# A change to a kernel

A Trainium2 kernel in Tile. Each change is traced through the code before it is run; then its result is given, and at the end why.

## The kernel

This version passes the check below.

~~~python
from contextlib import ExitStack
import concourse.bass as bass
import concourse.tile as tile
from concourse import mybir
from concourse.ap import dram_disjoint_views
from concourse.masks import make_identity, make_upper_triangular
from concourse._compat import with_exitstack
F32 = mybir.dt.float32
I32 = mybir.dt.int32
BF16 = mybir.dt.bfloat16
F32R = mybir.dt.float32r
DRAM = bass.MemoryType.DRAM
AF = mybir.ActivationFunctionType
OP = mybir.AluOpType
AX = mybir.AxisListType
PSUM = bass.MemoryType.PSUM
P = 128
LEAKY_SLOPE = 0.2
LN_EPS = 1e-5
@with_exitstack
def kernel_body(
    ctx: ExitStack,
    tc: tile.TileContext,
    x: bass.AP,
    adj: bass.AP,
    adj_t: bass.AP,
    gnn0_wt: bass.AP,
    gnn0_b: bass.AP,
    gate_w: bass.AP,
    gate_b: bass.AP,
    ffn0_w1: bass.AP,
    ffn0_w2: bass.AP,
    ffn0_w3: bass.AP,
    gnn1_w: bass.AP,
    gnn1_a: bass.AP,
    router_w1: bass.AP,
    router_b1: bass.AP,
    router_w2: bass.AP,
    router_b2: bass.AP,
    ffn1_w1: bass.AP,
    ffn1_b1: bass.AP,
    ffn1_w2: bass.AP,
    ffn1_b2: bass.AP,
    ffn1_w3: bass.AP,
    ffn1_b3: bass.AP,
    out: bass.AP,
):
    nc = tc.nc
    N, D = x.shape
    E0, _, H0 = ffn0_w1.shape
    E1, _, H1 = ffn1_w1.shape
    RH = router_w1.shape[1]
    KD = D // P
    NT = -(-N // P)
    NP = NT * P
    NF = N // P
    BT = 4
    CHUNKS = [list(range(t, min(t + BT, NT))) for t in range(0, NT, BT)]
    GRAPH = [CHUNKS[:3]]
    while sum(map(len, GRAPH)) < len(CHUNKS):
        c = sum(map(len, GRAPH))
        GRAPH.append(CHUNKS[c : c + (2 if len(CHUNKS) - c > 2 else 1)])
    DL = D - 1
    assert RH == P and D == KD * P
    def rows(t):
        return min(P, N - t * P)
    SLOTS0 = (2 * N - E0) // P + E0
    S1 = 2 * P
    SLOTS1 = (2 * N - E1) // S1 + E1
    FAR = 1 << 20
    const = ctx.enter_context(tc.tile_pool(name="const", bufs=1))
    keep = ctx.enter_context(tc.tile_pool(name="keep", bufs=1))
    dram = ctx.enter_context(tc.tile_pool(name="dram", bufs=1, space=DRAM))
    work = ctx.enter_context(tc.tile_pool(name="work", bufs=2))
    ps_mm = ctx.enter_context(tc.tile_pool(name="ps_mm", bufs=4, space=PSUM))
    ps_acc = ctx.enter_context(tc.tile_pool(name="ps_acc", bufs=4, space=PSUM))
    xs = keep.tile([P, NT, D], F32, name="xs")
    hd = dram.tile([NP, D], F32, name="hd")
    lists = [
        dram.tile([E * NP + 2 * P, 3], I32, name=f"list{i}") for i, E in enumerate((E0, E1))
    ]
    views = [dram_disjoint_views(li[:, :], 2 * NT) for li in lists]
    zd = dram.tile([2 * NP, D], F32, name="zd")
    zviews = dram_disjoint_views(zd[:, :], max(SLOTS0, 2 * SLOTS1))
    if NF < NT:
        nc.vector.memset(xs[:, NF, :], 0.0)
        nc.sync.dma_start(xs[: N - NF * P, NF, :], x[NF * P :, :])
    for blk in CHUNKS:
        full = [t for t in blk if t < NF]
        nc.sync.dma_start(
            xs[:, full[0] : full[-1] + 1, :],
            x[full[0] * P : (full[-1] + 1) * P, :].rearrange("(t p) d -> p t d", p=P),
        )
    def row_bc(v, name):
        n = v.shape[0]
        t = const.tile([P, n], F32, name=name)
        nc.scalar.dma_start(t, bass.AP(tensor=v.tensor, offset=v.offset, ap=[[0, P], [1, n]]))
        return t
    def by_chunk(w, name):
        t = const.tile([P, w.shape[0] // P, w.shape[1]], F32, name=name)
        nc.scalar.dma_start(t, w.rearrange("(k p) m -> p k m", p=P))
        return t
    w0t, w0r = by_chunk(gnn0_wt, "w0t"), row_bc(gnn0_wt[DL, :], "w0r")
    w1t, w1r = by_chunk(gnn1_w, "w1t"), row_bc(gnn1_w[DL, :], "w1r")
    gw = by_chunk(gate_w, "gw")
    gb = row_bc(gate_b, "gb")
    a_bc = row_bc(gnn1_a[D:], "a_bc")
    rw1 = by_chunk(router_w1, "rw1")
    rb1 = const.tile([P, 1], F32, name="rb1")
    nc.scalar.dma_start(rb1, router_b1.rearrange("(p o) -> p o", o=1))
    rw2 = const.tile([P, E1], F32, name="rw2")
    nc.scalar.dma_start(rw2, router_w2)
    rb2 = row_bc(router_b2, "rb2")
    ident = const.tile([P, P], F32, name="ident")
    make_identity(nc, ident)
    half = const.tile([P, BT], F32, name="half")
    nc.vector.memset(half, -0.5)
    ones = const.tile([P, P], F32, name="ones")
    nc.vector.memset(ones, 1.0)
    ones_h = const.tile([P, P], BF16, name="ones_h")
    nc.vector.memset(ones_h, 1.0)
    before_h = const.tile([P, P], BF16, name="before_h")
    make_upper_triangular(nc, before_h, val=1.0, diag=False)
    def iota(name, shape, pattern, base, mult, dtype=F32):
        t = const.tile(shape, dtype, name=name)
        nc.gpsimd.iota(t, pattern=pattern, base=base, channel_multiplier=mult,
                       allow_small_or_imprecise_dtypes=True)
        return t
    rev = iota("rev", [P, BT, E0], [[0, BT], [-1, E0]], E0, 0)
    start_e = iota("start_e", [P, BT, E0], [[0, BT], [NP, E0]], 0, 0)
    def slot_numbers(name, size, back):
        t = const.tile([P, 4], F32, name=name)
        nc.gpsimd.iota(t[:, 0:2], pattern=[[-back, 2]], base=0, channel_multiplier=1, allow_small_or_imprecise_dtypes=True)
        nc.gpsimd.iota(t[:, 2:3], pattern=[[0, 1]], base=0, channel_multiplier=size, allow_small_or_imprecise_dtypes=True)
        nc.vector.tensor_scalar(t[:, 3:4], t[:, 0:1], float(back), None, op0=OP.is_lt)
        return t
    slot_p = slot_numbers("slot_p", P, 2)
    slot_p1 = slot_numbers("slot_p1", S1, 3)
    where = const.tile([P, NT, 2, 3], I32, name="where")
    nc.gpsimd.iota(where, pattern=[[2 * P, NT], [1, 2], [0, 3]], base=0, channel_multiplier=2)
    nc.gpsimd.iota(where[:, :, :, 1], pattern=[[P, NT], [0, 2]], base=0, channel_multiplier=1)
    where_w = where.bitcast(F32)[:, :, :, 2]
    none = const.tile([P, 1], F32, name="none")
    nc.vector.tensor_scalar(none, slot_p[:, 0:1], float(N - NF * P), None, op0=OP.is_ge)
    some = const.tile([P, 1], F32, name="some")
    nc.vector.tensor_scalar(some, none, -1.0, 1.0, op0=OP.mult, op1=OP.add)
    nc.vector.tensor_scalar(none, none, float(FAR), None, op0=OP.mult)
    with tc.tile_pool(name="init", bufs=1) as init:
        idle = init.tile([P, (E0 * NP + 2 * P) // P, 3], I32, name="idle")
        nc.vector.memset(idle, 0)
        nc.vector.memset(idle[:, :, 0], FAR)
        for li in lists:
            nc.gpsimd.dma_start(li.rearrange("(p c) w -> p c w", p=P), idle[:, : li.shape[0] // P, :])
        zrow = init.tile([2, D], F32, name="zrow")
        nc.vector.memset(zrow, 0.0)
        if N < NP:
            nc.gpsimd.dma_start(zd[2 * N :, :], zrow[: 2 * (NP - N), :])
    def norm(ts):
        n = len(ts)
        st = work.tile([P, BT, 6], F32, name="ln_st")
        mv = work.tile([P, BT, 2], F32, name="ln_mv")
        for i, t in enumerate(ts):
            nc.vector.bn_stats(st[:, i, :], xs[:, t, :])
            nc.vector.bn_aggr(mv[:, i, :], st[:, i, :])
        rstd = work.tile([P, BT], F32, name="ln_rstd")
        nc.vector.tensor_scalar(rstd[:, :n], mv[:, :n, 1], LN_EPS, None, op0=OP.add)
        nc.gpsimd.tensor_tensor(rstd[:, :n], rstd[:, :n], half[:, :n], op=OP.pow)
        nmr = work.tile([P, BT], F32, name="ln_nmr")
        nc.vector.scalar_tensor_tensor(nmr[:, :n], mv[:, :n, 0], -1.0, rstd[:, :n], op0=OP.mult, op1=OP.mult)
        h = work.tile([P, BT, D], F32, name="ln_h")
        for i, t in enumerate(ts):
            nc.scalar.activation(h[:, i, :], xs[:, t, :], AF.Identity, bias=nmr[:, i : i + 1],
                                 scale=rstd[:, i : i + 1])
        return h
    def dispatch(blk, logits, E, rows_of, seen, second_softmax):
        n, t0 = len(blk), blk[0]
        def col(name):
            return work.tile([P, BT], F32, name=name)[:, :n]
        def full(name):
            return work.tile([P, BT, E0], F32, name=name)[:, :n, :E]
        def bc(c):
            return c[:, :, None].to_broadcast([P, n, E])
        rv = rev[:, :n, :E]
        m, s, p = col("t_m"), col("t_s"), full("t_p")
        nc.vector.tensor_reduce(m, logits, AX.X, OP.max)
        nc.vector.tensor_tensor(p, logits, bc(m), op=OP.subtract)
        nc.scalar.activation(p, p, AF.Exp)
        nc.vector.tensor_reduce(s, p, AX.X, OP.add)
        nc.vector.reciprocal(s, s)
        nc.vector.tensor_tensor(p, p, bc(s), op=OP.mult)
        v, hot = [], []
        for i in range(2):
            vi, ki, eq = col(f"t_v{i}"), col(f"t_k{i}"), full(f"t_h{i}")
            nc.vector.tensor_reduce(vi, p, AX.X, OP.max)
            nc.vector.tensor_tensor(eq, p, bc(vi), op=OP.is_equal)
            nc.vector.tensor_tensor(eq, eq, rv, op=OP.mult)
            nc.vector.tensor_reduce(ki, eq, AX.X, OP.max)
            nc.vector.tensor_tensor(eq, rv, bc(ki), op=OP.is_equal)
            if i == 0:
                nc.vector.scalar_tensor_tensor(p, eq, -2.0, p, op0=OP.mult, op1=OP.add)
            v.append(vi)
            hot.append(eq)
        if second_softmax:
            nc.vector.tensor_sub(v[1], v[1], v[0])
            nc.scalar.activation(v[1], v[1], AF.Exp)
            nc.vector.memset(v[0], 1.0)
        nc.vector.tensor_add(s, v[0], v[1])
        nc.vector.reciprocal(s, s)
        for i in range(2):
            nc.vector.tensor_mul(where_w[:, t0 : t0 + n, i], v[i], s)
        took = work.tile([P, BT, E0], BF16, name="t_took")[:, :n, :E]
        nc.vector.tensor_tensor(took, hot[0], hot[1], op=OP.add)
        if blk[-1] >= NF:
            nc.vector.tensor_scalar(took[:, n - 1, :], took[:, n - 1, :], some, None, op0=OP.mult)
        yield
        ps = ps_mm.tile([P, 512], F32, name="mm")
        pos = ps[:, : n * E].rearrange("p (t e) -> p t e", e=E)
        nc.tensor.matmul(pos, ones_h, seen[:, None, :].to_broadcast([P, n, E]), start=True, stop=False)
        for i in range(n - 1):
            nc.tensor.matmul(pos[:, i + 1 :, :], ones_h, took[:, i : i + 1, :].to_broadcast([P, n - 1 - i, E]),
                             start=False, stop=False)
        nc.tensor.matmul(pos, before_h, took, start=False, stop=True)
        at = full("t_at")
        nc.vector.tensor_tensor(at, pos, start_e[:, :n, :E], op=OP.add)
        sums = work.tile([P, E0], BF16, name="t_sums")[:, :E]
        with nc.allow_low_precision("counts up to the number of tiles"):
            nc.vector.tensor_reduce(sums, took.rearrange("p t e -> p e t"), AX.X, OP.add)
        nc.vector.tensor_tensor(seen, seen, sums, op=OP.add)
        idx = work.tile([P, 2, BT], I32, name="t_idx")
        for i in range(2):
            nc.vector.tensor_tensor(hot[i], hot[i], at, op=OP.mult)
            nc.vector.tensor_reduce(v[i], hot[i], AX.X, OP.add)
            if blk[-1] >= NF:
                nc.vector.tensor_scalar(v[i][:, n - 1 :], v[i][:, n - 1 :], none, None, op0=OP.max)
            nc.vector.tensor_copy(idx[:, i, :n], v[i])
        for j in range(n):
            for i in range(2):
                nc.gpsimd.indirect_dma_start(
                    out=rows_of[2 * (t0 + j) + i],
                    out_offset=bass.IndirectOffsetOnAxis(ap=idx[:, i, j : j + 1], axis=0),
                    in_=where[:, t0 + j, i, :], in_offset=None, bounds_check=E * NP - 1, oob_is_err=False,
                )
    def slot_table(E, seen, size, slot_p):
        ps = ps_acc.tile([P, 512], F32, name="acc")
        nc.tensor.matmul(ps[:, :E], ones_h, seen, start=True, stop=True)
        def small(name, w=E, dtype=F32):
            return work.tile([P, w], dtype, name=name, bufs=1)
        end, d = small("s_end"), small("s_d")
        nt = small("s_nt", E, I32)
        nc.vector.tensor_scalar(nt, ps[:, :E], float(size - 1), None, op0=OP.add)
        nc.vector.tensor_scalar(nt, nt, size.bit_length() - 1, None, op0=OP.arith_shift_right)
        nc.vector.tensor_copy(d, nt)
        nc.vector.tensor_tensor_scan(end, ones[:, :E], d, 0.0, op0=OP.mult, op1=OP.add)
        le, hot, es = small("s_le", E + 1), small("s_hot"), small("s_es", 2)
        for i in (1, 0):
            nc.vector.tensor_scalar(le[:, 1:], end, slot_p[:, i : i + 1], None, op0=OP.is_le)
            nc.vector.tensor_reduce(es[:, i : i + 1], le[:, 1:], AX.X, OP.add)
        nc.vector.tensor_scalar(es, es, float(E - 1), None, op0=OP.min)
        nc.vector.memset(le[:, 0:1], 1.0)
        nc.vector.tensor_tensor(hot, le[:, :E], le[:, 1:], op=OP.subtract)
        nc.vector.tensor_tensor(d, end, d, op=OP.subtract)
        nc.vector.scalar_tensor_tensor(d, d, -float(size), start_e[:, 0, :E], op0=OP.mult, op1=OP.add)
        nc.vector.tensor_tensor(hot, hot, d, op=OP.mult)
        at = small("s_at", 1)
        nc.vector.tensor_reduce(at, hot, AX.X, OP.add)
        nc.vector.scalar_tensor_tensor(at, le[:, E:], float(E * NP), at, op0=OP.mult, op1=OP.add)
        out = small("s_out", 3, I32)
        nc.vector.tensor_copy(out[:, 0:1], es[:, 0:1])
        nc.vector.tensor_scalar(out[:, 1:2], at, slot_p[:, 2:3], float(E * NP), op0=OP.add, op1=OP.min)
        nc.vector.tensor_scalar(at, es[:, 0:1], es[:, 1:2], None, op0=OP.not_equal)
        nc.vector.tensor_tensor(out[:, 2:3], at, slot_p[:, 3:4], op=OP.max)
        return out
    def expert(table, s, E):
        return (nc.sync.value_load(table[s : s + 1, 0:1], min_val=0, max_val=E - 1),
                nc.sync.value_load(table[s : s + 1, 2:3], min_val=0, max_val=1))
    def load(tile_, source, which):
        e, new = which
        nc.sync.dma_start(tile_, source(bass.ds(e, 1)), cond=new, bounds_check="skip_entire_dma")
    def places(table, s, E, rows_of, size):
        at = nc.sync.value_load(table[s : s + 1, 1:2], min_val=0, max_val=E * NP)
        who = io.tile([P, size // P, 3], I32, name="who", bufs=10)
        nc.sync.dma_start(who, rows_of[bass.ds(at, size), :].rearrange("(h p) w -> p h w", p=P))
        return who
    def rows_in(who):
        n = who.shape[1]
        xg = io.tile([P, n, D], F32, name="xg")
        for h in range(n):
            nc.gpsimd.indirect_dma_start(
                out=xg[:, h, :], out_offset=None, in_=hd,
                in_offset=bass.IndirectOffsetOnAxis(ap=who[:, h, 1:2], axis=0),
            )
        return xg
    def turned(xg):
        n = xg.shape[1]
        ps = ps_mm.tile([P, KD, n * P], F32, name="mm")
        for h in range(n):
            for k in range(KD):
                nc.tensor.transpose(ps[:, k, h * P : (h + 1) * P], xg[:, h, k:D:KD], ident)
        xT = io.tile([P, KD, n * P], F32, name="xT")
        nc.scalar.copy(xT, ps)
        return xT
    def rows_out(s, who, y):
        n = who.shape[1]
        for h in range(n):
            nc.gpsimd.indirect_dma_start(
                out=zviews[n * s + h], out_offset=bass.IndirectOffsetOnAxis(ap=who[:, h, 0:1], axis=0),
                in_=y[:, h, :], in_offset=None, bounds_check=2 * NP - 1, oob_is_err=False,
            )
    def weight(who, h):
        return who.bitcast(F32)[:, h, 2:3]
    def results(blk, zp):
        n, t0 = len(blk), blk[0]
        z = zp.tile([P, BT, 2, D], F32, name="z")
        nc.sync.dma_start(z[:, :n], zd[2 * t0 * P : 2 * (t0 + n) * P, :].rearrange("(t p k) d -> p t k d", p=P, k=2))
        return z
    def load_mask(adjs, big, block, g, value, op):
        c0, c1 = block[0][0] * P, min((block[-1][-1] + 1) * P, N)
        cols, ce = c1 - c0, -(-(c1 - c0) // 2) * 2
        kr = rows(g[0])
        def tile_of(pool, dtype, name):
            return pool.tile([P, 4 * BT * P], dtype, name=name)[:, : len(g) * ce].rearrange("p (t i) -> p t i", i=ce)
        a = tile_of(adjs, I32, "adj")
        src = adj_t[g[0] * P : g[0] * P + kr * len(g), c0:c1]
        if kr == P:
            nc.sync.dma_start(a[:, :, :cols], src.rearrange("(t p) i -> p t i", p=P))
        else:
            for lo, hi in ((0, kr // 16 * 16), (kr // 16 * 16, kr)):
                nc.sync.dma_start(a[lo:hi, 0, :cols], src[lo:hi, :])
        mask = tile_of(big, F32R, "big")
        nc.vector.tensor_scalar(mask[:kr, :, :cols], a[:kr, :, :cols], value, None, op0=op)
        if ce > cols:
            nc.vector.memset(mask[:kr, :, cols:].bitcast(F32), 0.0)
        return mask
    def extended(w, r, name):
        t = const.tile([P, KD, D + 1], F32, name=name)
        nc.vector.tensor_tensor(t[:, :, :D], w, r[:, None, :].to_broadcast([P, KD, D]), op=OP.subtract)
        nc.vector.memset(t[:, : KD - 1, D:], 0.0)
        nc.vector.tensor_scalar(t[:, KD - 1, D:], slot_p[:, 0:1], float(P - 1), None, op0=OP.is_equal)
        return t
    def graph(name, prepare, value, op, wx, update, after, steps, between=None):
        with ExitStack() as st:
            y = st.enter_context(tc.tile_pool(name=f"y{name}", bufs=1)).tile([P, NT, 2, D], F32R, name=f"y{name}")
            adjs = st.enter_context(tc.tile_pool(name=f"adjs{name}", bufs=3))
            big = st.enter_context(tc.tile_pool(name=f"big{name}", bufs=3))
            tmp = st.enter_context(tc.tile_pool(name=f"tmp{name}", bufs=2))
            def finish(blk, aT):
                n, t0 = len(blk), blk[0]
                for i, t in enumerate(blk):
                    r = rows(t)
                    ps = ps_mm.tile([P, D + 1], F32, name="mm")
                    for k in range(KD):
                        nc.tensor.matmul(ps[:r], aT[:, k, i * P : i * P + r], wx[:, k, :],
                                         start=(k == 0), stop=(k == KD - 1))
                    rden = work.tile([P, 1], F32, name="rden", bufs=4)
                    nc.vector.reciprocal(rden[:r], ps[:r, D:])
                    update(t, r, ps, rden)
                    if i == 1:
                        yield
                yield
                h = norm(blk)
                nc.sync.dma_start(hd[t0 * P : (t0 + n) * P, :].rearrange("(t p) d -> p t d", p=P), h[:, :n, :])
                yield
                hT = tmp.tile([P, KD, BT * P], F32, name="hT", bufs=1)
                for k in range(KD):
                    ps = ps_mm.tile([P, BT * P], F32, name="mm")
                    for i in range(n):
                        nc.tensor.transpose(ps[:, i * P : (i + 1) * P], h[:, i, k * P : (k + 1) * P], ident)
                    nc.scalar.copy(hT[:, k, : n * P], ps[:, : n * P])
                yield
                yield from after(blk, hT)
            post, left = iter(()), 0
            for b, block in enumerate(GRAPH):
                group = max(1, 4 // len(block))
                groups = [list(range(g, min(g + group, NF))) for g in range(0, NF, group)]
                groups += [[NF]] if NF < NT else []
                if b == 0:
                    prepare(y, CHUNKS[0])
                acc = {}
                for c, blk in enumerate(block):
                    pool, nm = (ps_acc, "acc") if c < 2 else (ps_mm, "mm")
                    acc[c] = [pool.tile([P, BT * P], F32, name=nm) for _ in range(KD)]
                for gi, g in enumerate(groups):
                    if b == 0 and g[0] % BT == 0 and g[0] // BT + 1 < len(CHUNKS):
                        prepare(y, CHUNKS[g[0] // BT + 1])
                    mask = load_mask(adjs, big, block, g, value, op)
                    kr = rows(g[0])
                    for c, blk in enumerate(block):
                        i0 = c * BT * P
                        w = min(BT * P, mask.shape[2] - i0)
                        for jj, j in enumerate(g):
                            for k in range(KD):
                                for part in range(2):
                                    nc.tensor.matmul(
                                        acc[c][k][:, :w], y[:kr, j, part, k * P : (k + 1) * P], mask[:kr, jj, i0 : i0 + w],
                                        start=(j == 0 and part == 0), stop=(j == NT - 1 and part == 1),
                                    )
                    for _ in range(-(-left // (len(groups) - gi))):
                        next(post)
                        left -= 1
                assert next(post, None) is None
                parts = []
                for c, blk in enumerate(block):
                    w = min(BT * P, (block[-1][-1] + 1) * P - block[c][0] * P, N - block[c][0] * P)
                    aT = tmp.tile([P, KD, BT * P], F32, name="aT", bufs=3)
                    nc.scalar.copy(aT[:, 0, :w], acc[c][0][:, :w])
                    nc.vector.tensor_copy(aT[:, 1, :w], acc[c][1][:, :w])
                    parts.append((blk, aT))
                post, left = (x for p in parts for x in finish(*p)), steps * len(parts)
                if b == 0 and between:
                    between()
            for _ in post:
                pass
    def choose(n, lhs, rhs, E, bias):
        ps = ps_mm.tile([P, BT * P], F32, name="mm")
        for k, (a, b) in enumerate(zip(lhs, rhs)):
            nc.tensor.matmul(ps[:E, : n * P], a, b[:, : n * P], start=(k == 0), stop=(k == len(lhs) - 1))
        lt = work.tile([E0, BT * P], F32, name="lt")
        nc.scalar.copy(lt[:E, : n * P], ps[:E, : n * P])
        ps = ps_mm.tile([P, BT * P], F32, name="mm")
        for i in range(n):
            nc.tensor.transpose(ps[:, i * E : (i + 1) * E], lt[:E, i * P : (i + 1) * P], ident[:E, :E])
        logits = work.tile([P, BT, E0], F32, name="logits")[:, :n, :E]
        nc.vector.tensor_tensor(logits, ps[:, : n * E].rearrange("p (t e) -> p t e", e=E),
                                bias[:, None, :].to_broadcast([P, n, E]), op=OP.add)
        return logits
    seen0 = keep.tile([P, E0], BF16, name="seen0")
    nc.vector.memset(seen0, 0.0)
    seen1 = keep.tile([P, E1], BF16, name="seen1")
    nc.vector.memset(seen1, 0.0)
    def prepare0(y, g):
        nc.vector.memset(y[:, g[0] : g[-1] + 1, 0, DL:].bitcast(F32), 1.0)
        nc.vector.memset(y[:, g[0] : g[-1] + 1, 1, DL:].bitcast(F32), 0.0)
        h = norm(g)
        for i, t in enumerate(g):
            nc.scalar.copy(y[:, t, 0, :DL], h[:, i, :DL])
            nc.vector.tensor_tensor(y[:, t, 1, :DL], h[:, i, :DL], y[:, t, 0, :DL].bitcast(F32), op=OP.subtract)
    def update0(t, r, ps, rden):
        nc.vector.scalar_tensor_tensor(xs[:r, t, :], ps[:r, :D], rden[:r], xs[:r, t, :], op0=OP.mult, op1=OP.add)
    def after0(blk, hT):
        logits = choose(len(blk), [gw[:, k, :] for k in range(KD)], [hT[:, k, :] for k in range(KD)], E0, gb)
        yield
        yield from dispatch(blk, logits, E0, views[0], seen0, False)
        yield
    wx = {}
    def operands():
        wx[0] = extended(w0t, w0r, "w0x")
        nc.scalar.dma_start(wx[0][DL % P : DL % P + 1, DL // P, :D], gnn0_b.rearrange("(o d) -> o d", o=1))
        wx[1] = extended(w1t, w1r, "w1x")
        t = work.tile([P, BT, D], F32, name="ln_h")
        wa, wr = t[:, :KD, :], t[:, KD : KD + 1, :].rearrange("p o (k m) -> p (o k) m", k=KD)
        nc.vector.tensor_tensor(wa, w1t, a_bc[:, None, :].to_broadcast([P, KD, D]), op=OP.mult)
        wc = const.tile([P, KD], F32, name="wc")
        nc.vector.tensor_reduce(wc, wa, AX.X, OP.add)
        nc.vector.tensor_copy(wr, wc[:, :, None].to_broadcast([P, KD, P]))
        ps = ps_mm.tile([P, KD, P], F32, name="mm")
        for k in range(KD):
            nc.tensor.matmul(ps[:, k, :], wr[:, k, :], ident, start=True, stop=True)
        wa_bc = const.tile([P, D], F32, name="wa_bc")
        nc.scalar.copy(wa_bc, ps.rearrange("p k m -> p (k m)"))
        nshift = const.tile([P, 1], F32, name="nshift")
        nc.scalar.activation(t[:, 0, :], wa_bc, AF.Square, accum_out=nshift)
        root = const.tile([P, 1], F32, name="root")
        nc.vector.memset(root, 0.5)
        nc.gpsimd.tensor_tensor(nshift, nshift, root, op=OP.pow)
        nc.vector.tensor_scalar(nshift, nshift, -1.001 * D ** 0.5, 60.0, op0=OP.mult, op1=OP.add)
        nc.vector.tensor_scalar(nshift, nshift, 0.0, None, op0=OP.min)
        wx["a"], wx["c"] = wa_bc, nshift
    class Later:
        def __init__(self, i):
            self.i = i
        def __getitem__(self, at):
            return wx[self.i][at]
    graph("0", prepare0, 1.0, OP.is_equal, Later(0), update0, after0, 7, operands)
    NC0 = H0 // P
    stage = ctx.enter_context(ExitStack())
    io = stage.enter_context(tc.tile_pool(name="io", bufs=3))
    wts = stage.enter_context(tc.tile_pool(name="wts", bufs=1))
    table0 = slot_table(E0, seen0, P, slot_p)
    w0 = [
        (
            wts.tile([P, KD, H0], F32, name=f"w1_{b}"),
            wts.tile([P, KD, H0], F32, name=f"w2_{b}"),
            wts.tile([P, NC0 // 2, 2, D], F32, name=f"w3_{b}"),
        )
        for b in range(2)
    ]
    WB, BB = 3 * 2 * H1, 3 * 2 * H1 + D
    w1d = dram.tile([E1, P, BB + 2 * 2], F32, name="w1d")
    for i, w in enumerate((ffn1_w1, ffn1_w2, ffn1_w3)):
        nc.scalar.dma_start(w1d[:, :, i * 2 * H1 : (i + 1) * 2 * H1], w.rearrange("e (p k) h -> e p (k h)", k=2))
    nc.scalar.dma_start(w1d[:, :, WB:BB],
                        bass.AP(tensor=ffn1_b3.tensor, offset=ffn1_b3.offset, ap=[[D, E1], [0, P], [1, D]]))
    for i, b in enumerate((ffn1_b1, ffn1_b2)):
        nc.scalar.dma_start(w1d[:, :, BB + 2 * i : BB + 2 * i + 2], b.rearrange("e (p c) -> e p c", c=2))
    def load0_hidden(s, which):
        for i, w in enumerate((ffn0_w1, ffn0_w2)):
            load(w0[s % 2][i], lambda e: w[e].rearrange("o (p k) h -> p (o k) h", k=KD), which)
    def load0_out(s, which):
        load(w0[s % 2][2], lambda e: ffn0_w3[e].rearrange("o (a p b) d -> p (o a) b d", p=P, b=2), which)
    def hidden0(s, xT):
        ps = []
        for w in w0[s % 2][:2]:
            q = ps_mm.tile([P, NC0, P], F32, name="mm")
            for c in range(NC0):
                for k in range(KD):
                    h0 = (c // 2) * 2 * P + c % 2
                    nc.tensor.matmul(q[:, c, :], w[:, k, h0 : h0 + 2 * P - 1 : 2], xT[:, k, :],
                                     start=(k == 0), stop=(k == KD - 1))
            ps.append(q)
        hid = io.tile([P, NC0, P], F32, name="hid")
        nc.scalar.activation(hid, ps[0], AF.Silu)
        nc.vector.tensor_mul(hid, hid, ps[1])
        return hid
    def out0(s, who, hid):
        w3 = w0[s % 2][2]
        ps = ps_acc.tile([P, 512], F32, name="acc")
        for c in range(NC0):
            nc.tensor.matmul(ps[:, :D], hid[:, c, :], w3[:, c // 2, c % 2, :], start=(c == 0), stop=(c == NC0 - 1))
        y = io.tile([P, 1, D], F32, name="y")
        nc.vector.tensor_scalar(y[:, 0, :], ps[:, :D], weight(who, 0), None, op0=OP.mult)
        rows_out(s, who, y)
    who, xg, xT, hid, which = {}, {}, {}, {}, {}
    for s in range(-3, SLOTS0 + 1):
        if s + 3 < SLOTS0:
            who[s + 3] = places(table0, s + 3, E0, lists[0], P)
        if 0 <= s + 2 < SLOTS0:
            xg[s + 2] = rows_in(who[s + 2])
        if 0 <= s + 1 < SLOTS0:
            which[s + 1] = expert(table0, s + 1, E0)
            load0_hidden(s + 1, which[s + 1])
        if 0 <= s < SLOTS0:
            load0_out(s, which.pop(s))
        if 0 <= s + 1 < SLOTS0:
            xT[s + 1] = turned(xg.pop(s + 1))
        if 0 <= s < SLOTS0:
            hid[s] = hidden0(s, xT.pop(s))
        if 0 <= s - 1:
            out0(s - 1, who.pop(s - 1), hid.pop(s - 1))
    stage.close()
    stage = ctx.enter_context(ExitStack())
    zp = stage.enter_context(tc.tile_pool(name="zp", bufs=1))
    def prepare1(y, g):
        n = len(g)
        z = results(g, zp)
        for i, t in enumerate(g):
            nc.gpsimd.tensor_tensor(z[:, i, 0, :], z[:, i, 0, :], z[:, i, 1, :], op=OP.add)
            nc.vector.tensor_tensor(xs[:, t, :], xs[:, t, :], z[:, i, 0, :], op=OP.add)
        h = norm(g)
        er = work.tile([P, BT], F32, name="er")
        for i in range(n):
            prod = work.tile([P, D], F32, name="er_prod", bufs=1)
            nc.vector.scalar_tensor_tensor(prod, h[:, i, :], 1.0, wx["a"], op0=OP.mult, op1=OP.mult,
                                           accum_out=er[:, i : i + 1])
        w = work.tile([P, BT], F32, name="w")
        nc.scalar.activation(w[:, :n], er[:, :n], AF.Exp, bias=wx["c"])
        cols = y[:, g[0] : g[-1] + 1, :, :]
        nc.scalar.copy(cols[:, :, 0, DL], w[:, :n])
        nc.vector.tensor_tensor(cols[:, :, 1, DL], w[:, :n], cols[:, :, 0, DL].bitcast(F32), op=OP.subtract)
        for i, t in enumerate(g):
            nc.scalar.activation(y[:, t, 0, :DL], h[:, i, :DL], AF.Copy, scale=w[:, i : i + 1])
            nc.vector.scalar_tensor_tensor(y[:, t, 1, :DL], h[:, i, :DL], w[:, i : i + 1],
                                           y[:, t, 0, :DL].bitcast(F32), op0=OP.mult, op1=OP.subtract)
    def update1(t, r, ps, rden):
        o = work.tile([P, D], F32, name="upd")
        slope = work.tile([P, 1], F32, name="slope", bufs=4)
        nc.vector.tensor_scalar(slope[:r], rden[:r], LEAKY_SLOPE, None, op0=OP.mult)
        nc.scalar.activation(o[:r], ps[:r, :D], AF.Copy, scale=slope[:r])
        nc.vector.scalar_tensor_tensor(o[:r], ps[:r, :D], rden[:r], o[:r], op0=OP.mult, op1=OP.max)
        nc.vector.tensor_tensor(xs[:r, t, :], xs[:r, t, :], o[:r], op=OP.add)
    def after1(blk, hT):
        n = len(blk)
        rh = work.tile([P, BT * P], F32, name="rh")
        ps = ps_mm.tile([P, BT * P], F32, name="mm")
        for k in range(KD):
            nc.tensor.matmul(ps[:, : n * P], rw1[:, k, :], hT[:, k, : n * P], start=(k == 0), stop=(k == KD - 1))
        nc.scalar.activation(rh[:, : n * P], ps[:, : n * P], AF.Relu, bias=rb1)
        yield
        logits = choose(n, [rw2], [rh], E1, rb2)
        yield
        yield from dispatch(blk, logits, E1, views[1], seen1, True)
        yield
    graph("1", prepare1, 0.0, OP.not_equal, wx[1], update1, after1, 8)
    stage.close()
    NC1 = H1 // P
    io = ctx.enter_context(tc.tile_pool(name="io1", bufs=3))
    wts = ctx.enter_context(tc.tile_pool(name="wts1", bufs=1))
    table1 = slot_table(E1, seen1, S1, slot_p1)
    w1s = [wts.tile([P, BB + 2 * 2], F32, name=f"v_{b}") for b in range(3)]
    def weights1(s, i):
        return w1s[s % 3][:, i * 2 * H1 : (i + 1) * 2 * H1].rearrange("p (k h) -> p k h", k=2)
    def layer1(s, i, src):
        ps = ps_mm.tile([P, NC1, S1], F32, name="mm")
        dst = io.tile([P, NC1, S1], F32, name=f"h{i}")
        w = weights1(s, i)
        for c in range(NC1):
            for k in range(2):
                nc.tensor.matmul(ps[:, c, :], w[:, k, c : H1 : NC1], src[:, k, :], start=(k == 0), stop=(k == 1))
            nc.scalar.activation(dst[:, c, :], ps[:, c, :], AF.Relu,
                                 bias=w1s[s % 3][:, BB + 2 * i + c : BB + 2 * i + c + 1])
        return dst
    def out1(s, who, h2):
        ps = ps_acc.tile([P, 2, D], F32, name="acc")
        w = weights1(s, 2)
        for h in range(2):
            for c in range(NC1):
                nc.tensor.matmul(ps[:, h, :], h2[:, c, h * P : (h + 1) * P], w[:, c, :],
                                 start=(c == 0), stop=(c == NC1 - 1))
        y = io.tile([P, 2, D], F32, name="y")
        nc.vector.tensor_tensor(y, ps, w1s[s % 3][:, None, WB:BB].to_broadcast([P, 2, D]), op=OP.add)
        for h in range(2):
            nc.vector.tensor_scalar(y[:, h, :], y[:, h, :], weight(who, h), None, op0=OP.mult)
        rows_out(s, who, y)
    who, xg, xT, h1, h2 = {}, {}, {}, {}, {}
    for s in range(-4, SLOTS1 + 1):
        if s + 4 < SLOTS1:
            who[s + 4] = places(table1, s + 4, E1, lists[1], S1)
        if 0 <= s + 3 < SLOTS1:
            xg[s + 3] = rows_in(who[s + 3])
        if 0 <= s - 1 < SLOTS1:
            out1(s - 1, who.pop(s - 1), h2.pop(s - 1))
        if 0 <= s + 2 < SLOTS1:
            load(w1s[(s + 2) % 3], lambda e: w1d[e].rearrange("o p w -> p (o w)"), expert(table1, s + 2, E1))
        if 0 <= s < SLOTS1:
            h2[s] = layer1(s, 1, h1.pop(s))
        if 0 <= s + 1 < SLOTS1:
            h1[s + 1] = layer1(s + 1, 0, xT.pop(s + 1))
        if 0 <= s + 2 < SLOTS1:
            xT[s + 2] = turned(xg.pop(s + 2))
    for blk in CHUNKS:
        z = results(blk, io)
        for i, t in enumerate(blk):
            for k in range(2):
                nc.vector.tensor_tensor(xs[:, t, :], xs[:, t, :], z[:, i, k, :], op=OP.add)
        full = [t for t in blk if t < NF]
        nc.sync.dma_start(
            out[full[0] * P : (full[-1] + 1) * P, :].rearrange("(t p) d -> p t d", p=P),
            xs[:, full[0] : full[-1] + 1, :],
        )
        if blk[-1] >= NF:
            nc.sync.dma_start(out[NF * P :, :], xs[: N - NF * P, NF, :])
_INS = [
    ("x", "x", False), ("adj", "adj", False), ("adj_t", "adj", True),
    ("gnn0_wt", "L0_gnn_W", True), ("gnn0_b", "L0_gnn_b", False),
    ("gate_w", "L0_ffn_gate_w", False), ("gate_b", "L0_ffn_gate_b", False),
    ("ffn0_w1", "L0_ffn_w1", False), ("ffn0_w2", "L0_ffn_w2", False), ("ffn0_w3", "L0_ffn_w3", False),
    ("gnn1_w", "L1_gnn_W", False), ("gnn1_a", "L1_gnn_a", False),
    ("router_w1", "L1_ffn_router_w1", False), ("router_b1", "L1_ffn_router_b1", False),
    ("router_w2", "L1_ffn_router_w2", False), ("router_b2", "L1_ffn_router_b2", False),
    ("ffn1_w1", "L1_ffn_expert_w1", False), ("ffn1_b1", "L1_ffn_expert_b1", False),
    ("ffn1_w2", "L1_ffn_expert_w2", False), ("ffn1_b2", "L1_ffn_expert_b2", False),
    ("ffn1_w3", "L1_ffn_expert_w3", False), ("ffn1_b3", "L1_ffn_expert_b3", False),
]
def kernel(**inputs):
    import numpy as np
    import concourse.bacc as bacc
    from concourse.bass_utils import run_bass_kernel_spmd
    nc = bacc.Bacc("TRN2", target_bir_lowering=False, num_devices=1)
    arrays, args = {}, []
    for name, source, transposed in _INS:
        a = np.asarray(inputs[source])
        a = np.ascontiguousarray(a.T if transposed else a)
        arrays[f"in_{name}"] = a
        args.append(nc.dram_tensor(f"in_{name}", a.shape, mybir.dt.from_np(a.dtype), kind="ExternalInput").ap())
    shape = np.asarray(inputs["x"]).shape
    args.append(nc.dram_tensor("out_x", shape, F32, kind="ExternalOutput").ap())
    with tile.TileContext(nc) as tc:
        kernel_body(tc, *args)
    r = run_bass_kernel_spmd(nc, [arrays], core_ids=[0])
    return r.results[0]["out_x"]
~~~

## The check

Each version is built for the chip and then run in the instruction-level simulator with its race detector on. The run must end, and the outputs must be finite and agree with the reference within bounds. A version can fail by a data race, a semaphore race, a deadlock, NaN or inf, wrong values, a read of memory that it has not written, or a refusal by the build. The simulator fills memory that was never written with NaN and refuses most reads of bytes that still belong to an earlier tile. Tile gives a tile its slot at its first write; tiles of one tag take their slots in the order in which the code first writes them, while other ready work may be reordered; a deadlock over slots is found when the kernel is built.

## Change 1, to the kernel above

~~~diff
--- before.py
+++ after.py
@@ -82,15 +82,6 @@
     views = [dram_disjoint_views(li[:, :], 2 * NT) for li in lists]
     zd = dram.tile([2 * NP, D], F32, name="zd")
     zviews = dram_disjoint_views(zd[:, :], max(SLOTS0, 2 * SLOTS1))
-    if NF < NT:
-        nc.vector.memset(xs[:, NF, :], 0.0)
-        nc.sync.dma_start(xs[: N - NF * P, NF, :], x[NF * P :, :])
-    for blk in CHUNKS:
-        full = [t for t in blk if t < NF]
-        nc.sync.dma_start(
-            xs[:, full[0] : full[-1] + 1, :],
-            x[full[0] * P : (full[-1] + 1) * P, :].rearrange("(t p) d -> p t d", p=P),
-        )
     def row_bc(v, name):
         n = v.shape[0]
         t = const.tile([P, n], F32, name=name)
@@ -100,17 +91,6 @@
         t = const.tile([P, w.shape[0] // P, w.shape[1]], F32, name=name)
         nc.scalar.dma_start(t, w.rearrange("(k p) m -> p k m", p=P))
         return t
-    w0t, w0r = by_chunk(gnn0_wt, "w0t"), row_bc(gnn0_wt[DL, :], "w0r")
-    w1t, w1r = by_chunk(gnn1_w, "w1t"), row_bc(gnn1_w[DL, :], "w1r")
-    gw = by_chunk(gate_w, "gw")
-    gb = row_bc(gate_b, "gb")
-    a_bc = row_bc(gnn1_a[D:], "a_bc")
-    rw1 = by_chunk(router_w1, "rw1")
-    rb1 = const.tile([P, 1], F32, name="rb1")
-    nc.scalar.dma_start(rb1, router_b1.rearrange("(p o) -> p o", o=1))
-    rw2 = const.tile([P, E1], F32, name="rw2")
-    nc.scalar.dma_start(rw2, router_w2)
-    rb2 = row_bc(router_b2, "rb2")
     ident = const.tile([P, P], F32, name="ident")
     make_identity(nc, ident)
     half = const.tile([P, BT], F32, name="half")
@@ -145,16 +125,28 @@
     some = const.tile([P, 1], F32, name="some")
     nc.vector.tensor_scalar(some, none, -1.0, 1.0, op0=OP.mult, op1=OP.add)
     nc.vector.tensor_scalar(none, none, float(FAR), None, op0=OP.mult)
-    with tc.tile_pool(name="init", bufs=1) as init:
-        idle = init.tile([P, (E0 * NP + 2 * P) // P, 3], I32, name="idle")
-        nc.vector.memset(idle, 0)
-        nc.vector.memset(idle[:, :, 0], FAR)
+    small = {}
+    def operands():
+        small["w0"] = by_chunk(gnn0_wt, "w0t"), row_bc(gnn0_wt[DL, :], "w0r")
+        small["w1"] = by_chunk(gnn1_w, "w1t"), row_bc(gnn1_w[DL, :], "w1r")
+        small["gw"], small["gb"] = by_chunk(gate_w, "gw"), row_bc(gate_b, "gb")
+        small["a"] = row_bc(gnn1_a[D:], "a_bc")
+        small["rw1"] = by_chunk(router_w1, "rw1")
+        small["rb1"] = const.tile([P, 1], F32, name="rb1")
+        nc.scalar.dma_start(small["rb1"], router_b1.rearrange("(p o) -> p o", o=1))
+        small["rw2"] = const.tile([P, E1], F32, name="rw2")
+        nc.scalar.dma_start(small["rw2"], router_w2)
+        small["rb2"] = row_bc(router_b2, "rb2")
         for li in lists:
-            nc.gpsimd.dma_start(li.rearrange("(p c) w -> p c w", p=P), idle[:, : li.shape[0] // P, :])
-        zrow = init.tile([2, D], F32, name="zrow")
-        nc.vector.memset(zrow, 0.0)
+            nc.scalar.dma_start(li.rearrange("(p c) w -> p c w", p=P), idle[:, : li.shape[0] // P, :])
         if N < NP:
-            nc.gpsimd.dma_start(zd[2 * N :, :], zrow[: 2 * (NP - N), :])
+            nc.scalar.dma_start(zd[2 * N :, :], zrow[: 2 * (NP - N), :])
+    idle = const.tile([P, (E0 * NP + 2 * P) // P, 3], I32, name="idle")
+    nc.gpsimd.memset(idle, 0)
+    nc.gpsimd.memset(idle[:, :, 0], FAR)
+    zrow = const.tile([2, D], F32, name="zrow")
+    nc.gpsimd.memset(zrow, 0.0)
+    last = {}
     def norm(ts):
         n = len(ts)
         st = work.tile([P, BT, 6], F32, name="ln_st")
@@ -169,8 +161,8 @@
         nc.vector.scalar_tensor_tensor(nmr[:, :n], mv[:, :n, 0], -1.0, rstd[:, :n], op0=OP.mult, op1=OP.mult)
         h = work.tile([P, BT, D], F32, name="ln_h")
         for i, t in enumerate(ts):
-            nc.scalar.activation(h[:, i, :], xs[:, t, :], AF.Identity, bias=nmr[:, i : i + 1],
-                                 scale=rstd[:, i : i + 1])
+            last["h"] = nc.scalar.activation(h[:, i, :], xs[:, t, :], AF.Identity, bias=nmr[:, i : i + 1],
+                                             scale=rstd[:, i : i + 1])
         return h
     def dispatch(blk, logits, E, rows_of, seen, second_softmax):
         n, t0 = len(blk), blk[0]
@@ -337,6 +329,17 @@
         nc.vector.memset(t[:, : KD - 1, D:], 0.0)
         nc.vector.tensor_scalar(t[:, KD - 1, D:], slot_p[:, 0:1], float(P - 1), None, op0=OP.is_equal)
         return t
+    def in_turn(those):
+        now, those = those[:2], those[2:]
+        while now:
+            for i, one in enumerate(list(now)):
+                try:
+                    next(one)
+                    yield
+                except StopIteration:
+                    now.remove(one)
+                    now += those[:1]
+                    those = those[1:]
     def graph(name, prepare, value, op, wx, update, after, steps, between=None):
         with ExitStack() as st:
             y = st.enter_context(tc.tile_pool(name=f"y{name}", bufs=1)).tile([P, NT, 2, D], F32R, name=f"y{name}")
@@ -360,7 +363,7 @@
                 h = norm(blk)
                 nc.sync.dma_start(hd[t0 * P : (t0 + n) * P, :].rearrange("(t p) d -> p t d", p=P), h[:, :n, :])
                 yield
-                hT = tmp.tile([P, KD, BT * P], F32, name="hT", bufs=1)
+                hT = tmp.tile([P, KD, BT * P], F32, name="hT")
                 for k in range(KD):
                     ps = ps_mm.tile([P, BT * P], F32, name="mm")
                     for i in range(n):
@@ -369,19 +372,22 @@
                 yield
                 yield from after(blk, hT)
             post, left = iter(()), 0
+            ready = [[t] for t in CHUNKS[0][:2]] + [CHUNKS[0][2:]] + CHUNKS[1:]
             for b, block in enumerate(GRAPH):
                 group = max(1, 4 // len(block))
                 groups = [list(range(g, min(g + group, NF))) for g in range(0, NF, group)]
                 groups += [[NF]] if NF < NT else []
-                if b == 0:
-                    prepare(y, CHUNKS[0])
                 acc = {}
                 for c, blk in enumerate(block):
                     pool, nm = (ps_acc, "acc") if c < 2 else (ps_mm, "mm")
                     acc[c] = [pool.tile([P, BT * P], F32, name=nm) for _ in range(KD)]
                 for gi, g in enumerate(groups):
-                    if b == 0 and g[0] % BT == 0 and g[0] // BT + 1 < len(CHUNKS):
-                        prepare(y, CHUNKS[g[0] // BT + 1])
+                    while b == 0 and ready and ready[0][0] < g[0] // BT * BT + 2 * BT:
+                        prepare(y, ready.pop(0))
+                        if between and len(ready) == len(CHUNKS) - 2:
+                            between[0]()
+                        if between and not ready:
+                            between[1]()
                     mask = load_mask(adjs, big, block, g, value, op)
                     kr = rows(g[0])
                     for c, blk in enumerate(block):
@@ -405,9 +411,7 @@
                     nc.scalar.copy(aT[:, 0, :w], acc[c][0][:, :w])
                     nc.vector.tensor_copy(aT[:, 1, :w], acc[c][1][:, :w])
                     parts.append((blk, aT))
-                post, left = (x for p in parts for x in finish(*p)), steps * len(parts)
-                if b == 0 and between:
-                    between()
+                post, left = in_turn([finish(*p) for p in parts]), steps * len(parts)
             for _ in post:
                 pass
     def choose(n, lhs, rhs, E, bias):
@@ -428,49 +432,62 @@
     seen1 = keep.tile([P, E1], BF16, name="seen1")
     nc.vector.memset(seen1, 0.0)
     def prepare0(y, g):
+        full = [t for t in g if t < NF]
+        nc.sync.dma_start(
+            xs[:, full[0] : full[-1] + 1, :],
+            x[full[0] * P : (full[-1] + 1) * P, :].rearrange("(t p) d -> p t d", p=P),
+        )
+        if g[-1] >= NF:
+            nc.vector.memset(xs[:, NF, :], 0.0)
+            nc.sync.dma_start(xs[: N - NF * P, NF, :], x[NF * P :, :])
         nc.vector.memset(y[:, g[0] : g[-1] + 1, 0, DL:].bitcast(F32), 1.0)
         nc.vector.memset(y[:, g[0] : g[-1] + 1, 1, DL:].bitcast(F32), 0.0)
         h = norm(g)
         for i, t in enumerate(g):
             nc.scalar.copy(y[:, t, 0, :DL], h[:, i, :DL])
-            nc.vector.tensor_tensor(y[:, t, 1, :DL], h[:, i, :DL], y[:, t, 0, :DL].bitcast(F32), op=OP.subtract)
+            last["lo"] = nc.vector.tensor_tensor(y[:, t, 1, :DL], h[:, i, :DL], y[:, t, 0, :DL].bitcast(F32),
+                                                 op=OP.subtract)
     def update0(t, r, ps, rden):
         nc.vector.scalar_tensor_tensor(xs[:r, t, :], ps[:r, :D], rden[:r], xs[:r, t, :], op0=OP.mult, op1=OP.add)
     def after0(blk, hT):
-        logits = choose(len(blk), [gw[:, k, :] for k in range(KD)], [hT[:, k, :] for k in range(KD)], E0, gb)
+        logits = choose(len(blk), [small["gw"][:, k, :] for k in range(KD)], [hT[:, k, :] for k in range(KD)], E0, small["gb"])
         yield
         yield from dispatch(blk, logits, E0, views[0], seen0, False)
         yield
     wx = {}
-    def operands():
-        wx[0] = extended(w0t, w0r, "w0x")
-        nc.scalar.dma_start(wx[0][DL % P : DL % P + 1, DL // P, :D], gnn0_b.rearrange("(o d) -> o d", o=1))
-        wx[1] = extended(w1t, w1r, "w1x")
-        t = work.tile([P, BT, D], F32, name="ln_h")
-        wa, wr = t[:, :KD, :], t[:, KD : KD + 1, :].rearrange("p o (k m) -> p (o k) m", k=KD)
-        nc.vector.tensor_tensor(wa, w1t, a_bc[:, None, :].to_broadcast([P, KD, D]), op=OP.mult)
-        wc = const.tile([P, KD], F32, name="wc")
-        nc.vector.tensor_reduce(wc, wa, AX.X, OP.add)
-        nc.vector.tensor_copy(wr, wc[:, :, None].to_broadcast([P, KD, P]))
-        ps = ps_mm.tile([P, KD, P], F32, name="mm")
-        for k in range(KD):
-            nc.tensor.matmul(ps[:, k, :], wr[:, k, :], ident, start=True, stop=True)
-        wa_bc = const.tile([P, D], F32, name="wa_bc")
-        nc.scalar.copy(wa_bc, ps.rearrange("p k m -> p (k m)"))
-        nshift = const.tile([P, 1], F32, name="nshift")
-        nc.scalar.activation(t[:, 0, :], wa_bc, AF.Square, accum_out=nshift)
-        root = const.tile([P, 1], F32, name="root")
-        nc.vector.memset(root, 0.5)
-        nc.gpsimd.tensor_tensor(nshift, nshift, root, op=OP.pow)
-        nc.vector.tensor_scalar(nshift, nshift, -1.001 * D ** 0.5, 60.0, op0=OP.mult, op1=OP.add)
-        nc.vector.tensor_scalar(nshift, nshift, 0.0, None, op0=OP.min)
+    def derived():
+        with tc.issue_after(last["h"].ins), tc.issue_after(last["lo"].ins):
+            wx[0] = extended(*small["w0"], "w0x")
+            nc.scalar.dma_start(wx[0][DL % P : DL % P + 1, DL // P, :D], gnn0_b.rearrange("(o d) -> o d", o=1))
+            wx[1] = extended(*small["w1"], "w1x")
+            t = work.tile([P, BT, D], F32, name="ln_h")
+            wa, wr = t[:, :KD, :], t[:, KD : KD + 1, :].rearrange("p o (k m) -> p (o k) m", k=KD)
+            nc.vector.tensor_tensor(wa, small["w1"][0], small["a"][:, None, :].to_broadcast([P, KD, D]), op=OP.mult)
+            wc = const.tile([P, KD], F32, name="wc")
+            nc.vector.tensor_reduce(wc, wa, AX.X, OP.add)
+            nc.vector.tensor_copy(wr, wc[:, :, None].to_broadcast([P, KD, P]))
+            ps = ps_mm.tile([P, KD, P], F32, name="mm")
+            for k in range(KD):
+                nc.tensor.matmul(ps[:, k, :], wr[:, k, :], ident, start=True, stop=True)
+            wa_bc = const.tile([P, D], F32, name="wa_bc")
+            nc.scalar.copy(wa_bc, ps.rearrange("p k m -> p (k m)"))
+            nshift = const.tile([P, 1], F32, name="nshift")
+            nc.scalar.activation(t[:, 0, :], wa_bc, AF.Square, accum_out=nshift)
+            root = const.tile([P, 1], F32, name="root")
+            nc.vector.memset(root, 0.5)
+            nc.gpsimd.tensor_tensor(nshift, nshift, root, op=OP.pow)
+            nc.vector.tensor_scalar(nshift, nshift, -1.001 * D ** 0.5, 60.0, op0=OP.mult, op1=OP.add)
+            nc.vector.tensor_scalar(nshift, nshift, 0.0, None, op0=OP.min)
         wx["a"], wx["c"] = wa_bc, nshift
+    def early():
+        with tc.issue_after(last["h"].ins):
+            operands()
     class Later:
         def __init__(self, i):
             self.i = i
         def __getitem__(self, at):
             return wx[self.i][at]
-    graph("0", prepare0, 1.0, OP.is_equal, Later(0), update0, after0, 7, operands)
+    graph("0", prepare0, 1.0, OP.is_equal, Later(0), update0, after0, 7, (early, derived))
     NC0 = H0 // P
     stage = ctx.enter_context(ExitStack())
     io = stage.enter_context(tc.tile_pool(name="io", bufs=3))
@@ -486,12 +503,13 @@
     ]
     WB, BB = 3 * 2 * H1, 3 * 2 * H1 + D
     w1d = dram.tile([E1, P, BB + 2 * 2], F32, name="w1d")
-    for i, w in enumerate((ffn1_w1, ffn1_w2, ffn1_w3)):
-        nc.scalar.dma_start(w1d[:, :, i * 2 * H1 : (i + 1) * 2 * H1], w.rearrange("e (p k) h -> e p (k h)", k=2))
-    nc.scalar.dma_start(w1d[:, :, WB:BB],
-                        bass.AP(tensor=ffn1_b3.tensor, offset=ffn1_b3.offset, ap=[[D, E1], [0, P], [1, D]]))
-    for i, b in enumerate((ffn1_b1, ffn1_b2)):
-        nc.scalar.dma_start(w1d[:, :, BB + 2 * i : BB + 2 * i + 2], b.rearrange("e (p c) -> e p c", c=2))
+    def pack1():
+        for i, w in enumerate((ffn1_w1, ffn1_w2, ffn1_w3)):
+            nc.scalar.dma_start(w1d[:, :, i * 2 * H1 : (i + 1) * 2 * H1], w.rearrange("e (p k) h -> e p (k h)", k=2))
+        nc.scalar.dma_start(w1d[:, :, WB:BB],
+                            bass.AP(tensor=ffn1_b3.tensor, offset=ffn1_b3.offset, ap=[[D, E1], [0, P], [1, D]]))
+        for i, b in enumerate((ffn1_b1, ffn1_b2)):
+            nc.scalar.dma_start(w1d[:, :, BB + 2 * i : BB + 2 * i + 2], b.rearrange("e (p c) -> e p c", c=2))
     def load0_hidden(s, which):
         for i, w in enumerate((ffn0_w1, ffn0_w2)):
             load(w0[s % 2][i], lambda e: w[e].rearrange("o (p k) h -> p (o k) h", k=KD), which)
@@ -508,7 +526,10 @@
                                      start=(k == 0), stop=(k == KD - 1))
             ps.append(q)
         hid = io.tile([P, NC0, P], F32, name="hid")
-        nc.scalar.activation(hid, ps[0], AF.Silu)
+        silu = nc.scalar.activation(hid, ps[0], AF.Silu)
+        if s == 8:
+            with tc.issue_after(silu.ins):
+                pack1()
         nc.vector.tensor_mul(hid, hid, ps[1])
         return hid
     def out0(s, who, hid):
@@ -534,16 +555,20 @@
             xT[s + 1] = turned(xg.pop(s + 1))
         if 0 <= s < SLOTS0:
             hid[s] = hidden0(s, xT.pop(s))
+        if s == SLOTS0 - 1:
+            spare = const.tile([P, 1], F32, name="spare")
+            nc.scalar.activation(spare, half[:, 0:1], AF.Exp, bias=hid[s][:, 0, 0:1], scale=0.0)
         if 0 <= s - 1:
             out0(s - 1, who.pop(s - 1), hid.pop(s - 1))
     stage.close()
     stage = ctx.enter_context(ExitStack())
-    zp = stage.enter_context(tc.tile_pool(name="zp", bufs=1))
+    zp = stage.enter_context(tc.tile_pool(name="zp", bufs=2))
     def prepare1(y, g):
         n = len(g)
         z = results(g, zp)
         for i, t in enumerate(g):
-            nc.gpsimd.tensor_tensor(z[:, i, 0, :], z[:, i, 0, :], z[:, i, 1, :], op=OP.add)
+            adder = nc.vector if t < BT else nc.gpsimd
+            adder.tensor_tensor(z[:, i, 0, :], z[:, i, 0, :], z[:, i, 1, :], op=OP.add)
             nc.vector.tensor_tensor(xs[:, t, :], xs[:, t, :], z[:, i, 0, :], op=OP.add)
         h = norm(g)
         er = work.tile([P, BT], F32, name="er")
@@ -572,10 +597,10 @@
         rh = work.tile([P, BT * P], F32, name="rh")
         ps = ps_mm.tile([P, BT * P], F32, name="mm")
         for k in range(KD):
-            nc.tensor.matmul(ps[:, : n * P], rw1[:, k, :], hT[:, k, : n * P], start=(k == 0), stop=(k == KD - 1))
-        nc.scalar.activation(rh[:, : n * P], ps[:, : n * P], AF.Relu, bias=rb1)
+            nc.tensor.matmul(ps[:, : n * P], small["rw1"][:, k, :], hT[:, k, : n * P], start=(k == 0), stop=(k == KD - 1))
+        nc.scalar.activation(rh[:, : n * P], ps[:, : n * P], AF.Relu, bias=small["rb1"])
         yield
-        logits = choose(n, [rw2], [rh], E1, rb2)
+        logits = choose(n, [small["rw2"]], [rh], E1, small["rb2"])
         yield
         yield from dispatch(blk, logits, E1, views[1], seen1, True)
         yield
@@ -626,18 +651,19 @@
             h1[s + 1] = layer1(s + 1, 0, xT.pop(s + 1))
         if 0 <= s + 2 < SLOTS1:
             xT[s + 2] = turned(xg.pop(s + 2))
-    for blk in CHUNKS:
-        z = results(blk, io)
+    tail = ctx.enter_context(tc.tile_pool(name="tail", bufs=len(CHUNKS)))
+    zs = [results(blk, tail) for blk in CHUNKS]
+    for blk, z in zip(CHUNKS, zs):
         for i, t in enumerate(blk):
             for k in range(2):
                 nc.vector.tensor_tensor(xs[:, t, :], xs[:, t, :], z[:, i, k, :], op=OP.add)
         full = [t for t in blk if t < NF]
-        nc.sync.dma_start(
+        nc.scalar.dma_start(
             out[full[0] * P : (full[-1] + 1) * P, :].rearrange("(t p) d -> p t d", p=P),
             xs[:, full[0] : full[-1] + 1, :],
         )
         if blk[-1] >= NF:
-            nc.sync.dma_start(out[NF * P :, :], xs[: N - NF * P, NF, :])
+            nc.scalar.dma_start(out[NF * P :, :], xs[: N - NF * P, NF, :])
 _INS = [
     ("x", "x", False), ("adj", "adj", False), ("adj_t", "adj", True),
     ("gnn0_wt", "L0_gnn_W", True), ("gnn0_b", "L0_gnn_b", False),
~~~

### Trace

1. The hunks, in order.
 - The `xs` loads leave the prologue and move into `prepare0`.
 - The small weights, the fill of `lists` and the zero tail of `zd` move into `operands()`, on the scalar queue.
 - `idle` and `zrow` move from pool `init` to `const`, with GpSimd memsets.
 - `norm` and `prepare0` record `last["h"]` and `last["lo"]`.
 - `in_turn` interleaves the `finish` generators.
 - `hT` goes from one buffer to two.
 - `ready` replaces the two `prepare` calls. The hooks are now `early` and `derived`.
 - `pack1` runs at `s == 8`. `spare` is a new `Exp` activation.
 - `zp` gets two buffers, and vector does the adds for `t < BT`.
 - `tail` has `len(CHUNKS)` buffers, and the output DMAs go on scalar.

2. Names. `slot_table` defines its own local function `small`, which hides the dict only there. `operands` now exists once, above `graph`, and the later definition is `derived`. `idle` and `zrow` are bound after the `def`, but before `graph` calls `early`. Readers of `gw`, `gb`, `rw1`, `rb1`, `rw2` and `rb2` all use the dict. No stale name is left.

3. Shape facts. `zrow[: 2 * (NP - N), :]` has only two rows, so N is NP or NP-1. The `turned` tile `[P, KD, n*P]` with n=2 fits a 2 KiB bank only for KD up to 2, and `acc[c][1]` needs KD of at least 2. So D=256. N itself is not printed.

4. Does `ready` prepare each tile before its matmul? Let C be `len(CHUNKS)`, with the code's three-chunk first block. Initially `ready` is `[0],[1],[2,3],[4..7],...`, of length C+2. At g=[0] the limit is 8, so four entries pop and the length is C-2, which calls `early` after chunk 1. At g=[4] the limit is 12, so chunk 2 pops. At g=[8] chunk 3 pops. The last chunk starts at 4(C-1) and pops when g reaches 4(C-2). Its own matmuls come four groups later. For C=4, `derived` falls at g=[8]. Each `y[:kr, j]` has a writer.

5. Are the xs bytes whole? For t=NF, `prepare0` does the memset of `xs[:, NF, :]`, then the partial DMA, then `norm`. The full tiles load in the same call. The single-tile calls `[0]` and `[1]` slice `xs[:, 0:1]` and `xs[:, 1:2]`. `y` columns DL are set per call. The first read of every row follows its write, and Tile tracks those dependencies.

6. Is `wx[0]` bound when `finish` runs? `Later(0)` looks it up only inside `finish`, which is first advanced in block 1 or in the final drain. `derived` ran in block 0. `graph("1", ..., wx[1], ...)` is evaluated afterwards as well. Bound in time.

7. Could `issue_after` close a cycle? `last["h"].ins` is an already traced ACT instruction, and `last["lo"].ins` a traced vector one. The added edges lead from these to later instructions on the same engine. The `ln_h` scratch `t` waits for the norm two allocations back, whose readers do not depend on `derived`. In block 0 chunk c=2 holds two of the four `mm` banks, so the one taken by `derived` has a slot. No edge points backwards.

8. `in_turn` count. A `finish` yields at i==1, after the updates, after the hd DMA and after hT: four. `after0` adds its own, one from dispatch and one last: seven. `after1` adds one more: eight. StopIteration passes without a yield, so three parts give 21 or 24, matching `steps * len(parts)` provided each chunk has at least two tiles, as before. The assert then sees None.

9. Slots under interleaving. Two generators A and B are live.
 - `ln_h`: A's norm, B's norm, then A's transposes. Two are live out of two.
 - `hT`: A's, B's, then A's `choose`. Two are live, matching the new bufs=2. One buffer would have blocked here.
 - `rh`, `logits`, `t_h0`, `t_took`: A's and B's first halves, then A's second. Two are live.
 - `aT`: three buffers for three parts.
 - `mm`: no bank stays held across a yield, and post runs beside blocks of at most two chunks, which use `acc`.
 The third generator enters only after one has ended, so it never asks for a third live slot.

10. `seen` and dispatch. The matmul that reads `seen`, the update and the scatters all lie after dispatch's single yield, without another between them. A's second half therefore ends before B's begins. Chunks get disjoint positions. `views` stay separate per (tile, choice).

11. List initialisation. The fill is now an ACT DMA, traced in `early`, before any scatter. Queue order would not order it against the GpSimd DMA, as the Trainium skill's DMA page on bandwidth and descriptors says. Tile supplies the semaphore through the tile accesses. The tail of `zd` is likewise written before `results` reads it. The second memset of `idle` touches the same partitions as the first, hence the same cores.

12. `pack1` at s=8. SLOTS0 is `(2*N - E0)//P + E0`. With NT at least 9 it exceeds 8 for ordinary E0, so `w1d` is filled before stage 1 loads it. `silu.ins` is on ACT, as are the DMAs.

13. `spare`: scale 0.0 and a `[P,1]` bias from `hid[s]`, still present because the pop comes at s+1. It gives exp of a hidden value, finite unless that value passes about 88. It is never read.

14. Graph 1: the vector add has both inputs in `z` in SBUF, both starting at partition 0, so it is legal. `z` with two buffers is consumed within each `prepare1`.

15. Space. Additions in graph 1 include hT 4 KiB, zp 8 KiB, `zrow` 1 KiB and `idle` about 3 KiB if E0=8 and NT=32. For NT=16, xs 16 + y 32 + masks 48 + tmp 20 + zp 16 + work about 22 + const about 17 is near 171 KiB, under 208. For NT=32 it would be near 219, over. N is not shown, so the total cannot be formed. The tail pool takes 8 KiB per chunk after the graph pools close, and `io1` loses its 24 KiB of z.

16. Tail: all C `results` reads are issued first, each with its own buffer, so no slot wait arises. The scalar output DMAs follow the vector adds by dependency.

17. Weighing. No ordering or slot fault was found. The riskiest access is the interleaved use of `hT`, closed by its default of two buffers against `now, those = those[:2], those[2:]`. The remaining risk is SBUF space at a large N, a build refusal. A pass is forecast.

Verdict before the run: it passes the check (chance of passing: 77 in 100).

### Result

The version passed the check.

## Why change 1 passed

A near version deadlocked:

~~~text
DeadlockException: Deadlock detected!
Tile hT_1121 (needed by I-1127, InstTensorCopy from kernel.py::369) is waiting for a slot of tag 'hT' (without tag= or offset=, a tile's tag is its name) of pool 'tmp0' (bufs=1); all of that tag's slots are held by hT_1088.
Tile mm_1167 (needed by I-1168, InstMatmult from kernel.py::418) is waiting for a slot of tag 'mm' (without tag= or offset=, a tile's tag is its name) of pool 'ps_mm' (bufs=4); all of that tag's slots are held by mm_1122, mm_1128, mm_1135, mm_1141.
[cut]
~~~

From that version to this one:

~~~diff
--- before.py
+++ after.py
@@ -331,12 +331,14 @@
         return t
     def in_turn(those):
-        those = list(those)
-        while those:
-            for one in list(those):
+        now, those = those[:2], those[2:]
+        while now:
+            for i, one in enumerate(list(now)):
                 try:
                     next(one)
                     yield
                 except StopIteration:
-                    those.remove(one)
+                    now.remove(one)
+                    now += those[:1]
+                    those = those[1:]
     def graph(name, prepare, value, op, wx, update, after, steps, between=None):
         with ExitStack() as st:
@@ -362,5 +364,5 @@
                 nc.sync.dma_start(hd[t0 * P : (t0 + n) * P, :].rearrange("(t p) d -> p t d", p=P), h[:, :n, :])
                 yield
-                hT = tmp.tile([P, KD, BT * P], F32, name="hT", bufs=1)
+                hT = tmp.tile([P, KD, BT * P], F32, name="hT")
                 for k in range(KD):
                     ps = ps_mm.tile([P, BT * P], F32, name="mm")
~~~

The place at issue is `hT` once `in_turn` interleaves the `finish` generators. A writes `hT`, yields, and B writes its own before A's `choose` has read the first. In this version `hT` drops `bufs=1` and takes the default of pool `tmp0`, `bufs=2`, while `now, those = those[:2], those[2:]` keeps at most two generators live. Each live chunk therefore has a slot.

The near version ran all three parts in turn with one slot. Its message shows `hT_1088` holding the only slot and `hT_1121` waiting in the copy I-1127. The matmul I-1168, which likely belongs to A's `choose` and would release `hT_1088`, waits for `mm_1167`. The four `mm` slots are held by `mm_1122`, `mm_1128`, `mm_1135` and `mm_1141`, likely the two transpose outputs each of B and C, whose copies wait for `hT`. That closes the cycle.

The deciding rule comes from the stated slot rule and the message: a slot is taken at first write, in code order within a tag, and freed only after its last access, read or write. The old kernel kept `bufs=1` safe because its chained generator finished one chunk before starting the next. Which of the two edits alone would suffice was not run.

On a chip. No chip run of this version is shown, and a pass in the simulator leaves that open.

The trace in hindsight. The forecast was right. Step 9 decided it: two live `hT` tiles against two slots. Its remark "One buffer would have blocked here" is not borne out if it means a deadlock. With two live generators, B's transposes hold only two of the four `mm` slots, so A's `choose` can still take one, read its `hT` and release it. The near version's message shows three live parts and all four `mm` slots held. Recounted: seven and eight yields per part, 21 and 24 for three; four entries of `ready` popped at the first group, leaving C-2; `hT` 4 KiB and `zp` 8 KiB more. The pass settles the space doubt of step 15 for the shape tested; that step assumed NT and E0 and rounded the work and const sums, since N is not printed. It also shows that `spare` in step 13 caused no failure of the check for this input.

To carry over. When generators that ran one after another are interleaved, count for each tag the tiles that live across a yield against its slots. Include the shared PSUM tag whose release waits on them.
